# A change to a kernel

A Trainium2 kernel in raw Bass. Each change is traced through the code before it is run; then its result is given, and at the end why.

## The inputs

From the reference program:

~~~python
kernel_name = 'mk_dlrm_tower_d1_rec_r8_baf3f6'
~~~

The reference program's inputs, by name, type and shape:

~~~text
dense_ctx: float32 [512, 16]
ids: int32 [512, 39]
tbl_0: float32 [125000, 16]
tbl_1: float32 [1250, 16]
tbl_2: float32 [125000, 16]
tbl_3: float32 [125000, 16]
tbl_4: float32 [1000, 16]
tbl_5: float32 [1000, 16]
tbl_6: float32 [1000, 16]
tbl_7: float32 [12500, 16]
tbl_8: float32 [125000, 16]
tbl_9: float32 [125000, 16]
tbl_10: float32 [125000, 16]
tbl_11: float32 [1000, 16]
tbl_12: float32 [1250, 16]
tbl_13: float32 [12500, 16]
tbl_14: float32 [125000, 16]
tbl_15: float32 [125000, 16]
tbl_16: float32 [1000, 16]
tbl_17: float32 [1250, 16]
tbl_18: float32 [12500, 16]
tbl_19: float32 [1250, 16]
tbl_20: float32 [1250, 16]
tbl_21: float32 [1250, 16]
tbl_22: float32 [12500, 16]
tbl_23: float32 [125000, 16]
tbl_24: float32 [12500, 16]
tbl_25: float32 [12500, 16]
tbl_26: float32 [1000, 16]
tbl_27: float32 [1250, 16]
tbl_28: float32 [1000, 16]
tbl_29: float32 [12500, 16]
tbl_30: float32 [1000, 16]
tbl_31: float32 [1000, 16]
tbl_32: float32 [125000, 16]
tbl_33: float32 [125000, 16]
tbl_34: float32 [1000, 16]
tbl_35: float32 [1250, 16]
tbl_36: float32 [125000, 16]
tbl_37: float32 [12500, 16]
tbl_38: float32 [12500, 16]
W_top1: float32 [272, 512]
b_top1: float32 [512]
W_top2: float32 [512, 256]
b_top2: float32 [256]
W_top3: float32 [256, 1]
L0_rec_W0: float32 [128, 1521]
L0_rec_W1: float32 [128, 4992]
~~~

## The kernel

This version passes the check below. Parts that the changes do not touch are left out, as marked.

~~~python
from contextlib import ExitStack
import numpy as np
import concourse.bass as bass
from concourse import mybir
F32 = mybir.dt.float32
F32R = mybir.dt.float32r
I32 = mybir.dt.int32
ALU = mybir.AluOpType
ACT = mybir.ActivationFunctionType
P = 128
B, F, D, H = 512, 39, 16, 128
M1, M2, DENSE = 512, 256, 16
TILES = B // P
CB = 512 // D
COLS = P // CB
NG, GB = 4, 8
GF = F + 1
CHUNKS = 6
LEFT = F * (F + 1) // 2 - CHUNKS * P
# ... lines 20 to 27 stand in the diff
def base_fields():
    extra = list(range(LEFT, LEFT + P - 3 * F))
# ... lines 30 to 55 left out
    uses = [("emb", 0), ("base", 0)] if first else [("tr", -1), ("emb", 0), ("base", 0), ("xT", -2)]
# ... lines 57 to 59 left out
T_FIRST, T_LATER, T_END = t_uses(True), t_uses(False), [("tr", -1), ("xT", -2), ("xT", -1)]
BEGIN = -5
# ... lines 62 to 78 stand in the diff
            return ctx.enter_context(nc.sbuf_tensor(name, shape, dt))
        def ps(name, shape):
            return ctx.enter_context(nc.psum_tensor(name, shape, F32))
# ... lines 82 to 89 stand in the diff
        ident_sb = sb("ident_sb", [P, P])
        base_sb = sb("base_sb", [P, 2, 512])
        prod = sb("prod", [P, STEPS, 2, 512])
        prod_hi = sb("prod_hi", [P, STEPS, 2, 512], F32R)
        prod_lo = sb("prod_lo", [P, LAST, 2, 512], F32R)
        w0_hi = sb("w0_hi", [P, CHUNKS + 1, H], F32R)
        w0_lo = sb("w0_lo", [P, CHUNKS, H], F32R)
        w1_sb = sb("w1_sb", [P, F, H])
        x1_sb = sb("x1_sb", [P, 2, 512])
        x1T_hi = sb("x1T_hi", [P, COLS, NG, H], F32R)
        x1T_lo = sb("x1T_lo", [P, COLS, NG, H], F32R)
        e_rows = sb("e_rows", [P, 2, NG, SPLIT])
        e_diag = [sb(f"e_diag{i}", [P, NG, 2, GB, GF], F32R) for i in range(COLS)]
        ones_sb = sb("ones_sb", [P, GB])
        gram_sb = sb("gram_sb", [P, GF, P])
        z1T = sb("z1T", [P, B])
        z2T = sb("z2T", [P, B])
# ... lines 107 to 110 left out
        z_lo = sb("z_lo", [P, 2, E], F32R)
        wt2_sb = sb("wt2_sb", [P, M1 // P, M2])
# ... lines 113 to 119 stand in the diff
        dense3_sb, wt1d3_sb = prod[0:LROWS, LAST, 0, :], prod[0:LROWS, LAST, 1, :]
        wt1_hi, wt1_lo = prod_hi[:, 0, :, :], prod_lo[:, 0, :, :]
# ... lines 122 to 131 left out
        h2_late = x1_sb[:, 1, 0:2 * P].rearrange("p (k n) -> p k n", n=P)
# ... lines 133 to 139 stand in the diff
        h1_ps = [sel_ps[m // 2][:, m % 2, 0:E] for m in range(M1 // P)]
        h2_ps = [x1_ps[:, 0:E], sel_ps[0][:, 0, 0:E]]
        y_ps = sel_ps[0][0:1, 1, :]
        h1_late_ps, h2_late_ps = sel_ps[1][:, 0, :], sel_ps[1][:, 1, 0:M2]
        ids_in = sem("ids_in")
# ... lines 145 to 153 stand in the diff
        w0_ready = sem("w0_ready")
        diag_zero = sem("diag_zero")
        diag_ready = sem("diag_ready")
        emb_hi_done = sem("emb_hi_done")
        emb_lo_done = sem("emb_lo_done")
# ... lines 159 to 172 left out
        z_done = sem("z_done")
        z_taken = sem("z_taken")
# ... lines 175 to 190 left out
        y_done = sem("y_done")
        y_out = sem("y_out")
        block = ctx.enter_context(nc.Block())
        @block.sync
# ... lines 195 to 204 stand in the diff
            sp.dma_start(w1_sb[:, :, :], w1).then_inc(w1_in, 16)
            sp.dma_start(wt1_sb[:, :, :], wt1[0:2 * P, :].rearrange("(k p) n -> p k n", p=P)).then_inc(tower_in, 16)
            sp.dma_start(wt2_sb[:, :, :], wt2.rearrange("(k p) n -> p k n", p=P)).then_inc(tower_in, 16)
            sp.dma_start(wt3_sb[:, :], wt3).then_inc(tower_in, 16)
            sp.dma_start(b1_sb[:, :], b1).then_inc(tower_in, 16)
# ... lines 210 to 251 stand in the diff
                return sel_r[:, c * P:(c + 1) * P]
            def samples(b0, n):
                return embT[:, b0:b0 + n, :].rearrange("p b d -> p (b d)")
# ... lines 255 to 266 stand in the diff
                if q == 3:
                    pe.wait_ge(embT_done, count(tile, 3, 1))
                for k in range(4):
                    mm = nc.tensor.transpose(emb_ps(q)[0:SPLIT, k * P:(k + 1) * P],
                                             emb_split[:, :, 4 * q + k], ident_sb[:, :])
# ... lines 272 to 278 stand in the diff
                t_turn(tile, ("tr", c))
                for g in range(NG):
                    b0 = (c % COLS) * CB + g * GB
# ... lines 282 to 286 left out
            def transpose_x1(tile, c):
                t_turn(tile, ("xT", c))
                pe.wait_ge(x1_taken, count(tile, COLS, c + 1))
                for g in range(NG):
                    mm = nc.tensor.transpose(t_ps[:, g * P:(g + 1) * P], x1_sb[:, c % 2, g * P:(g + 1) * P],
                                             ident_sb[:, :])
# ... lines 293 to 304 stand in the diff
                        mm = nc.tensor.matmul(sel_ps[s % 2][:, a, :], selector(1 + 2 * s + a), column(c),
                                              start=True, stop=True)
                else:
                    mm = nc.tensor.matmul(sel_ps[s % 2][0:LROWS, 0, :], selector(1 + CHUNKS)[:, 0:LROWS],
                                          column(c), start=True, stop=True)
# ... lines 310 to 318 stand in the diff
                    for a in range(2):
                        k = 2 * s + a
                        hi, lo = prod_hi[:, s, a, :], prod_lo[:, s, a, :]
# ... lines 322 to 327 left out
                mm.then_inc(main_done, 1)
            def gram(tile, c, g):
                if g == 0:
# ... lines 331 to 340 stand in the diff
                nc.tensor.matmul(o, x1T_hi[:, c % COLS, g, :], e_hi, start=True, stop=False)
                nc.tensor.matmul(o, x1T_hi[:, c % COLS, g, :], e_lo, start=False, stop=False)
                nc.tensor.matmul(o, x1T_lo[:, c % COLS, g, :], e_hi, start=False, stop=True).then_inc(g_done, 1)
            def layer2(tile, j0, j1):
                if j0 == 0:
                    pe.wait_ge(g_taken, count(tile, SLOTS, 0))
                for j in range(j0, j1):
                    mm = nc.tensor.matmul(z_ps[:, 0:P], w1_sb[:, j, :], gram_sb[:, j, :],
                                          start=(j == 0), stop=(j == F - 1))
                if j1 == F:
                    mm.then_inc(z_done, 1)
# ... lines 352 to 365 left out
            def tower2(m):
# ... lines 367 to 370 left out
                for k in range(M1 // P):
# ... lines 372 to 374 left out
                    mm = nc.tensor.matmul(h2_ps[m], wt2_lo[:, k, cols], h1_hi[:, k, :], start=False,
# ... lines 376 to 382 stand in the diff
                    base_rows(tile, 0)
                    for n in range(3):
                        partners(tile, n)
                for n in steps(tile):
                    c, s = divmod(n, STEPS)
                    if (n + 3 < 0 or not last) and n != -3:
                        partners(tile, n + 3)
                    if n < 0 or not last:
                        main(tile, n)
                    if n == -3 and not last:
                        partners(tile, 0)
                    if n == -4:
                        emb_rows(tile, -1)
                        if not last:
                            for q in range(4):
                                transpose_emb(tile, q)
                    if n == -3 and not last:
                        base_rows(tile, 0)
                    if s == 0 and n >= 0 and not last:
                        base_rows(tile, c + 1)
                    if n in (SLOTS + BEGIN - 1, BEGIN):
                        for g in range(2):
                            gram(tile, *((0, g) if n > 0 else (-4, g + 2)))
                    if n in (-3, -2):
                        for g in range(2):
                            gram(tile, -3, 2 * (n + 3) + g)
                    if 0 <= n < 4 and not first:
                        for i in range(2 * n, 2 * n + 2):
                            gram(tile, i // NG - 2, i % NG)
                    if last and 1 <= n <= M1 // P:
                        tower1(n - 1)
                    if Z_BEGIN <= n < Z_BEGIN + Z_STEPS and not first and not last:
                        j = n - Z_BEGIN
                        layer2(tile, j * F // Z_STEPS, (j + 1) * F // Z_STEPS)
                    if n == -2:
                        transpose_x1(tile, -2)
                    if s == 0 and n >= 0 and not (first and c == 0) and not (last and c > 0):
# ... lines 420 to 437 stand in the diff
                nc.tensor.matmul(o, wt1d3_r[:, cols], dense3_r[:, E:B], start=True, stop=False)
                nc.tensor.matmul(o, wt1_sb[:, 0, cols], z1T[:, E:B], start=False, stop=False)
                mm = nc.tensor.matmul(o, wt1_sb[:, 1, cols], z2T[:, E:B], start=False, stop=True)
            mm.then_inc(h1_late_ps_done, 1)
# ... lines 442 to 455 left out
            mm.then_inc(y_ps_done, 1)
        @block.scalar
        def _(act):
            def copy(o, i):
# ... lines 460 to 469 stand in the diff
                    act.wait_ge(t_full, t_count(tile, ("emb", 0)))
                else:
                    act.wait_ge(emb_turned, count(tile, 3, min(q + 1, 3)))
                done = copy(embT[:, :, 4 * q:4 * q + 4].rearrange("p b d -> p d b"),
                            emb_ps(q)[0:SPLIT, :].rearrange("p (d b) -> p d b", d=4))
# ... lines 475 to 486 stand in the diff
                act.wait_ge(t_full, t_count(tile, ("xT", c)))
                copy(x1T_hi[:, c % COLS, :, :].rearrange("p n h -> p (n h)"), t_ps[:, :]).then_inc(xT_hi_done, 1)
# ... lines 489 to 495 stand in the diff
                else:
                    copy(prod_hi[0:LROWS, s, 0, :], prod[0:LROWS, s, 0, :]).then_inc(hi_done, 1)
            def take_x1(tile, c):
                act.wait_ge(main_done, count(tile, SLOTS, STEPS * (c + 1)))
# ... lines 500 to 514 stand in the diff
                if i == 0:
                    act.wait_ge(tower_in, 5 * 16)
                act.wait_ge(main_done, TILES * SLOTS - 3 + i)
                copy([wt1_hi, wt2_hi][i], [wt1_sb, wt2_sb][i][:, :, :]).then_inc(wt_hi_done, 1)
            def take_h1(m):
                if m == 0:
                    act.wait_ge(main_done, TILES * SLOTS)
                    act.wait_ge(lo_done, TILES * SLOTS)
                act.wait_ge(h1_ps_done, m + 1)
# ... lines 524 to 530 stand in the diff
                        take_embT(tile, q)
                    take_base(tile, 0)
                    products_hi(tile, 0)
                for n in steps(tile):
# ... lines 535 to 570 left out
                    if last and n == 0:
# ... lines 572 to 587 stand in the diff
                relu(h2[:, m, :], h2_ps[m], b2_sb[:, m:m + 1]).then_inc(h2_done, 1)
# ... lines 589 to 591 left out
            act.wait_ge(h2_late_ps_done, 1)
# ... lines 593 to 615 stand in the diff
                    nc.vector.tensor_tensor(prod[:, s, :, :], sel_ps[s % 2][:, :, :], base,
                                            ALU.mult).then_inc(mult_done, 1)
                else:
                    nc.vector.tensor_tensor(prod[0:LROWS, s, 0, :], sel_ps[s % 2][0:LROWS, 0, :],
                                            base_sb[0:LROWS, c % 2, :], ALU.mult).then_inc(mult_done, 1)
# ... lines 621 to 627 stand in the diff
                             prod_hi[:, s, :, :].bitcast(F32)).then_inc(lo_done, 1)
                else:
                    subtract(prod_hi[32:64, s, 0, :], prod[32:64, s, 0, :],
                             prod_hi[32:64, s, 0, :].bitcast(F32)).then_inc(lo_done, 1)
            def take_x1T(tile, c):
                dve.wait_ge(xT_hi_done, count(tile, COLS, c + 1))
                subtract(x1T_lo[:, c % COLS, :, :].rearrange("p n h -> p (n h)"), t_ps[:, :],
# ... lines 635 to 643 stand in the diff
                subtract(z_lo[:, 1, :], z2T[:, 0:E], z_hi[:, 1, :].bitcast(F32)).then_inc(z_ready, 1)
# ... lines 645 to 648 left out
            def h1_low(m):
# ... lines 650 to 656 stand in the diff
                    multiply(tile, 1)
                    products_lo(tile, 0)
                for n in steps(tile):
                    c, s = divmod(n, STEPS)
                    if n + 2 < 0 or not last:
                        multiply(tile, n + 2)
                    if n + 1 < 0 or not last:
                        products_lo(tile, n + 1)
                    if n == BEGIN and not last:
                        split_emb(tile)
                    if n == -1:
                        take_x1T(tile, -2)
                    if s == 1 and n > 0 and not (first and c == 0) and not (last and c > 0):
                        take_x1T(tile, c - 1)
                    if n == Z_BEGIN + Z_STEPS and not first:
                        take_z(tile)
                    if last and n == 0:
                        weights_low(0)
# ... lines 675 to 707 stand in the diff
    partner, left = pair_tables()
    base = base_fields()
    sel = np.zeros((SPLIT, CHUNKS + 2, P), np.float32)
    rows = np.arange(P)
    left_rows = [(r + v, v, w) for r in (0, 32, 64) for v, w in left.items()]
    for s in range(2):
        sel[s * F + np.array(base), 0, rows] = 1
        for c in range(CHUNKS):
# ... lines 716 to 722 stand in the diff
                       + [(p, CHUNKS, i, j) for p, i, j in left_rows]):
        w0a[p, c] = w0[:, i * F + j]
        if i != j:
            w0b[p, c] = w0[:, j * F + i]
    dense, wt1 = np.asarray(inputs["dense_ctx"]), np.asarray(inputs["W_top1"])
    dense3, wt1d3 = np.zeros((LROWS, B), dense.dtype), np.zeros((LROWS, M1), wt1.dtype)
# ... lines 729 to 737 stand in the diff
        "ones_col": (np.arange(P)[:, None] // D == np.arange(GB)[None, :]).astype(np.float32),
# ... lines 739 to 745 left out
        "b1": np.asarray(inputs["b_top1"]).reshape(M1 // P, P).T,
# ... lines 747 to 753 stand in the diff
           for n, a in arrays.items()}
    out = nc.dram_tensor("y_dram", (1, B), F32, kind="ExternalOutput").ap()
    tables = [aps.pop(f"tbl_{f}") for f in range(F)]
    build(nc, tables=tables, out=out, **aps)
    r = run_bass_kernel_spmd(nc, [{f"{n}_dram": a for n, a in arrays.items()}], core_ids=[0])
    return r.results[0]["y_dram"].reshape(B, 1)
~~~

## The check

Each version is built for the chip and then run in the instruction-level simulator with its race detector on. The run must end, and the outputs must be finite and agree with the reference within bounds. A version can fail by a data race, a semaphore race, a deadlock, NaN or inf, wrong values, a read of memory that it has not written, or a refusal by the build. The simulator fills memory that was never written with NaN and refuses most reads of bytes that still belong to an earlier tile. The race detector takes semaphore waits and drains, with what follows from them, as order. Queue order serves between TensorE's matmuls and transposes, except in the row-tile case below; on another engine it does not order a compute instruction's write after an earlier compute instruction's read, whatever the distance. It also counts as data races, when nothing orders them, two engines on one PSUM bank and 32-partition quadrant, reads included; two matmuls from different row tiles of one tiling mode into one bank and quadrant; and two Pool instructions in which different Q7 cores both read or both write the same 16 partitions, the cores being counted from each operand's start partition. A wait on an engine's compute instruction covers its earlier compute instructions. Most reads of SBUF or PSUM bytes last written under another tensor's name are refused, padding included.

## Change 1, to the kernel above

~~~diff
--- before.py
+++ after.py
@@ -20,8 +20,23 @@
 STEPS = 4
 SLOTS = COLS * STEPS
 SPLIT = 2 * F
-PARTS = 3
-PF = F // PARTS
+ROWS_A, ROWS_B = 1000, 1250
+SPAN_A, SPAN_B = 8, 16
+KEYS_A, KEYS_B = ROWS_A // SPAN_A, -(-ROWS_B // SPAN_B)
+SIZES = [125000, 1250, 125000, 125000, 1000, 1000, 1000, 12500, 125000, 125000, 125000, 1000, 1250, 12500,
+         125000, 125000, 1000, 1250, 12500, 1250, 1250, 1250, 12500, 125000, 12500, 12500, 1000, 1250, 1000,
+         12500, 1000, 1000, 125000, 125000, 1000, 1250, 125000, 12500, 12500]
+FIELDS_A = [f for f in range(F) if SIZES[f] == ROWS_A]
+FIELDS_B = [f for f in range(F) if SIZES[f] == ROWS_B]
+ORDER = FIELDS_A + FIELDS_B + [f for f in range(F) if SIZES[f] > ROWS_B]
+NA, NB = len(FIELDS_A), len(FIELDS_B)
+SMALL = NA + NB
+LATE = 4
+B_ROW = 32
+KEY_ROWS = B_ROW + NB
+WA, WB = SPAN_A * D, SPAN_B * D
+PART_ENDS = [SMALL, SMALL + 11, F]
+PARTS = len(PART_ENDS)
 LAST = STEPS - 1
 E = B - P
 LROWS = 96
@@ -62,17 +77,23 @@
 END = 6
 Z_BEGIN, Z_STEPS = 4, 5
 def steps(tile):
-    return range(BEGIN if tile is not None else 0, END if isinstance(tile, int) else SLOTS + BEGIN)
+    return range(BEGIN if tile > 0 else 0, END if tile == TILES else SLOTS + BEGIN)
 def count(tile, per_tile, k):
-    return k if tile is None else tile * per_tile + (per_tile + k)
+    return tile * per_tile + k
 def t_count(tile, use):
-    if tile is None:
+    if tile == 0:
         return T_FIRST.index(use) + 1
+    before = (tile - 1) * len(T_LATER) + len(T_FIRST)
     if use == ("tr", -2):
-        return tile * len(T_LATER) + len(T_FIRST)
-    uses = T_END if isinstance(tile, int) else T_LATER
-    return tile * len(T_LATER) + (len(T_FIRST) + uses.index(use) + 1)
-def build(nc, ids, dense3, sel, ident, ones_col, w0a, w0b, w1, wt1, wt1d3, wt2, wt3, b1, b2, tables, out):
+        return before
+    uses = T_END if tile == TILES else T_LATER
+    return before + uses.index(use) + 1
+def part(p):
+    return (PART_ENDS[p - 1] if p else 0), PART_ENDS[p]
+def looked_up_fields(tile, p):
+    first, end = part(p)
+    return range(max(first, SMALL if tile == 0 else LATE), end)
+def build(nc, ids, keys, small, marks, dense3, sel, ident, ones_col, w0a, w0b, w1, wt1, wt1d3, wt2, wt3, b1, b2, tables, out):
     ctx = ExitStack()
     with ctx:
         def sb(name, shape, dt=F32):
@@ -82,8 +103,7 @@
         def sem(name):
             return ctx.enter_context(nc.semaphore(name))
         ids_sb = sb("ids_sb", [P, TILES * F], I32)
-        idx = sb("idx", [P, F], I32)
-        emb = sb("emb", [P, F * D])
+        emb = sb("emb", [P, TILES, F * D])
         emb_split = sb("emb_split", [P, SPLIT, D])
         embT = sb("embT", [SPLIT, P, D], F32R)
         sel_r = sb("sel_r", [SPLIT, (CHUNKS + 2) * P], F32R)
@@ -113,7 +133,31 @@
         wt3_sb = sb("wt3_sb", [P, M2 // P])
         b1_sb = sb("b1_sb", [P, M1 // P])
         b2_sb = sb("b2_sb", [P, M2 // P])
-        y_sb = sb("y_sb", [1, B])
+        y_sb = e_rows[0:1, :, :, :].rearrange("p c n f -> p (c n f)")[:, 0:B]
+        marks_sb = sb("marks_sb", [P, 2 + SPAN_B])
+        keys_sb = x1_sb[0:KEY_ROWS, 0, :].bitcast(I32)
+        keys_r = embT[0:KEY_ROWS, 0:B // D, :].rearrange("p b d -> p (b d)")
+        rows_r = embT[0:KEY_ROWS, B // D:B // D + 3, :].rearrange("p b d -> p (b d)")
+        place_a = sb("place_a", [P, TILES, NA], I32)
+        place_b = sb("place_b", [P, NB], I32)
+        gram_flat = gram_sb[:, :, :].rearrange("p j b -> p (j b)")
+        prod_hi_flat = prod_hi[:, :, :, :].rearrange("p s a n -> p (s a n)")
+        prod_lo_flat = prod_lo[:, :, :, :].rearrange("p s a n -> p (s a n)")
+        small_sb = gram_flat[0:KEYS_A, 0:NA * WA + NB * WB]
+        picked = gram_flat[:, NA * WA + NB * WB:NA * WA + NB * WB + 1024]
+        masks = gram_flat[:, NA * WA + NB * WB + 1024:]
+        mask_a = masks[:, 0:NA * SPAN_A].rearrange("p (f a) -> p f a", a=SPAN_A)
+        mask_b = masks[:, 128:128 + NB * SPAN_B].rearrange("p (f a) -> p f a", a=SPAN_B)
+        mask_l = masks[:, 256:256 + (TILES - 1) * LATE * SPAN_A].rearrange("p (t f a) -> p t f a", f=LATE, a=SPAN_A)
+        small_hi = prod_hi_flat[0:KEYS_A, 0:NA * WA + NB * WB]
+        small_lo_a = prod_lo_flat[0:KEYS_A, 0:NA * WA]
+        small_lo_b = x1T_hi[0:KEYS_A, :, :, :].rearrange("p c n h -> p (c n h)")
+        x1T_lo_flat = x1T_lo[0:KEYS_A, :, :, :].rearrange("p c n h -> p (c n h)")
+        hot_a = x1T_lo_flat[:, 0:NA * P]
+        hot_b = prod_lo_flat[0:KEYS_B, NA * WA:NA * WA + NB * P]
+        end_a, end_b = NA * P, NA * WA + NB * P
+        hot_l = [x1T_lo_flat[:, end_a:end_a + 2 * (B - P)].rearrange("k (f b) -> k f b", f=2),
+                 prod_lo_flat[0:KEYS_A, end_b:end_b + 2 * (B - P)].rearrange("k (f b) -> k f b", f=2)]
         w0a_sb = prod[:, 0, :, :].rearrange("p a n -> p (a n)")[:, 0:(CHUNKS + 1) * H]
         w0b_sb = prod[:, 1, :, :].rearrange("p a n -> p (a n)")[:, 0:(CHUNKS + 1) * H]
         sel_sb = prod[0:SPLIT, 2, :, :].rearrange("p a n -> p (a n)")
@@ -133,7 +177,8 @@
         sel_ps = [ps(f"sel_ps{i}", [P, 2, 512]) for i in range(2)]
         x1_ps = ps("x1_ps", [P, 512])
         t_ps = ps("t_ps", [P, 512])
-        gz_ps = [ps(f"gz_ps{i}", [P, 512]) for i in range(2)]
+        gz_pair = ps("gz_ps", [P, 2, 512])
+        gz_ps = [gz_pair[:, i, :] for i in range(2)]
         z_ps = gz_ps[1]
         def emb_ps(q):
             return [gz_ps[0], gz_ps[1], t_ps, gz_ps[0]][q]
@@ -145,9 +190,18 @@
         consts_in = sem("consts_in")
         w1_in = sem("w1_in")
         tower_in = sem("tower_in")
-        idx_ready = sem("idx_ready")
-        look_up_begun = sem("look_up_begun")
-        looked_up = [sem(f"looked_up{p}") for p in range(PARTS)]
+        keys_in = sem("keys_in")
+        small_in = sem("small_in")
+        looked_up = [[sem(f"looked_up{t}_{p}") for p in range(PARTS)] for t in range(TILES)]
+        rows_ready = sem("rows_ready")
+        keys_ready = sem("keys_ready")
+        spread_done = sem("spread_done")
+        hot_done = sem("hot_done")
+        small_hi_done = sem("small_hi_done")
+        small_ready = sem("small_ready")
+        found_done = sem("found_done")
+        picked_done = sem("picked_done")
+        small_done = sem("small_done")
         sel_ready = sem("sel_ready")
         w0_sum = sem("w0_sum")
         w0_hi_done = sem("w0_hi_done")
@@ -195,10 +249,12 @@
         def _(sp):
             sp.dma_start(ids_sb[:, :].rearrange("p (t f) -> p t f", f=F),
                          ids.rearrange("(t p) f -> p t f", p=P)).then_inc(ids_in, 16)
+            sp.dma_start(keys_sb, keys).then_inc(keys_in, 16)
+            sp.dma_start(marks_sb[:, :], marks).then_inc(keys_in, 16)
+            sp.dma_start(ident_sb[:, :], ident).then_inc(keys_in, 16)
             sp.dma_start(sel_sb, sel).then_inc(consts_in, 16)
             sp.dma_start(w0a_sb, w0a).then_inc(consts_in, 16)
             sp.dma_start(w0b_sb, w0b).then_inc(consts_in, 16)
-            sp.dma_start(ident_sb[:, :], ident).then_inc(consts_in, 16)
             sp.dma_start(ones_sb[:, :], ones_col).then_inc(consts_in, 16)
             sp.dma_start(dense3_sb, dense3).then_inc(consts_in, 16)
             sp.dma_start(wt1d3_sb, wt1d3).then_inc(consts_in, 16)
@@ -210,42 +266,30 @@
             sp.dma_start(b2_sb[:, :], b2).then_inc(tower_in, 16)
             sp.wait_ge(diag_ready, COLS)
             def diagonals(tile):
-                for c in range(0 if tile is None else -1, 0 if isinstance(tile, int) else COLS - 1):
+                for c in range(-1 if tile > 0 else 0, 0 if tile == TILES else COLS - 1):
                     sp.wait_ge(t_free, t_count(tile, ("tr", c)))
                     for g in range(GB):
                         rows = slice(g * D, (g + 1) * D)
                         sp.dma_start(e_diag[c % COLS][rows, :, :, g, 0:F].bitcast(F32),
                                      e_rows[rows, c % 2, :, :].rearrange("p n (s f) -> p n s f", s=2),
                                      ).then_inc(diag_in[c % COLS], 16)
-            diagonals(None)
-            with sp.Fori(0, TILES - 1) as u:
-                diagonals(u)
-            diagonals(TILES - 1)
+            for t in range(TILES + 1):
+                diagonals(t)
             sp.wait_ge(y_done, 1)
-            sp.dma_start(out, y_sb[:, :]).then_inc(y_out, 16)
+            sp.dma_start(out, y_sb).then_inc(y_out, 16)
             sp.wait_ge(y_out, 16)
         @block.gpsimd
         def _(pool):
             pool.wait_ge(ids_in, 16)
             def look_up(tile):
                 for p in range(PARTS):
-                    if tile is None:
-                        rows_of = ids_sb
-                    else:
-                        rows_of = idx
-                        pool.wait_ge(emb_lo_done, tile * PARTS + (p + 1))
-                        nc.gpsimd.tensor_copy(idx[:, p * PF:(p + 1) * PF],
-                                              ids_sb[:, bass.ds((tile + 1) * F + p * PF, PF)]).then_inc(idx_ready, 1)
-                        pool.wait_ge(idx_ready, tile * PARTS + (p + 1))
-                        pool.sem_inc(look_up_begun, 1)
-                    for f in range(p * PF, (p + 1) * PF):
+                    for f in looked_up_fields(tile, p):
                         pool.indirect_dma_start(
-                            emb[:, f * D:(f + 1) * D], None, tables[f],
-                            bass.IndirectOffsetOnAxis(ap=rows_of[:, f:f + 1], axis=0),
-                        ).then_inc(looked_up[p], 16)
-            look_up(None)
-            with pool.Fori(0, TILES - 1) as u:
-                look_up(u)
+                            emb[:, tile, f * D:(f + 1) * D], None, tables[f],
+                            bass.IndirectOffsetOnAxis(ap=ids_sb[:, tile * F + f:tile * F + f + 1], axis=0),
+                        ).then_inc(looked_up[tile][p], 16)
+            for t in range(TILES):
+                look_up(t)
         @block.tensor
         def _(pe):
             def selector(c):
@@ -255,12 +299,12 @@
             def column(c):
                 return samples(c % COLS * CB, CB)
             def t_turn(tile, use):
-                if tile is not None or use != T_FIRST[0]:
+                if tile > 0 or use != T_FIRST[0]:
                     pe.wait_ge(t_free, t_count(tile, use) - 1)
             def transpose_emb(tile, q):
                 if q == 0:
                     pe.wait_ge(emb_lo_done, count(tile, PARTS, PARTS))
-                if q < 2 and tile is not None:
+                if q < 2 and tile > 0:
                     pe.wait_ge(g_taken, count(tile, SLOTS, -3 * NG - 1 + q))
                 if q == 2:
                     t_turn(tile, ("emb", 0))
@@ -272,7 +316,7 @@
                 mm.then_inc(t_full if q == 2 else emb_turned, 1)
             def base_rows(tile, c):
                 t_turn(tile, ("base", c))
-                if tile is None and c == 0:
+                if tile == 0 and c == 0:
                     pe.wait_ge(embT_done, 3)
                 nc.tensor.matmul(t_ps[:, :], selector(0), column(c), start=True, stop=True).then_inc(t_full, 1)
             def emb_rows(tile, c):
@@ -293,12 +337,12 @@
                 mm.then_inc(t_full, 1)
             def partners(tile, n):
                 c, s = divmod(n, STEPS)
-                if tile is not None or n >= 2:
+                if tile > 0 or n >= 2:
                     pe.wait_ge(mult_done, count(tile, SLOTS, n - 1))
                 if n == 0:
                     pe.wait_ge(t_free, t_count(tile, ("emb", 0)))
                     pe.wait_ge(embT_done, count(tile, 3, 3))
-                    if tile is None:
+                    if tile == 0:
                         pe.wait_ge(sel_ready, 1)
                 if s < LAST:
                     for a in range(2):
@@ -310,9 +354,9 @@
                 mm.then_inc(sel_done, 1)
             def main(tile, n):
                 c, s = divmod(n, STEPS)
-                if tile is None and n == 0:
+                if tile == 0 and n == 0:
                     pe.wait_ge(w0_ready, 1)
-                if s == 0 and (tile is not None or c > 0):
+                if s == 0 and (tile > 0 or c > 0):
                     pe.wait_ge(x1_taken, count(tile, COLS, c))
                 pe.wait_ge(lo_done, count(tile, SLOTS, n + 1))
                 if s < LAST:
@@ -331,10 +375,10 @@
                     if c != -3:
                         pe.wait_ge(t_free, t_count(tile, ("xT", c)))
                     pe.wait_ge(diag_in[c % COLS], count(tile, 16 * GB, 16 * GB if c >= 0 else 0))
-                if tile is not None or g > 1:
+                if tile > 0 or g > 1:
                     pe.wait_ge(g_taken, count(tile, SLOTS, NG * c + g - 1))
-                if tile is not None and (c, g) == (0, 1):
-                    pe.wait_ge(z_taken, 2 * tile + 3)
+                if tile > 0 and (c, g) == (0, 1):
+                    pe.wait_ge(z_taken, 2 * tile)
                 o = gz_ps[g % 2][:, 0:GB * GF]
                 e_hi = e_diag[c % COLS][:, g, 0, :, :].rearrange("p b f -> p (b f)")
                 e_lo = e_diag[c % COLS][:, g, 1, :, :].rearrange("p b f -> p (b f)")
@@ -376,7 +420,7 @@
                                           stop=(k == M1 // P - 1))
                 mm.then_inc(h2_ps_done, 1)
             def do_tile(tile):
-                first, last = tile is None, isinstance(tile, int)
+                first, last = tile == 0, tile == TILES
                 if first:
                     for q in range(4):
                         transpose_emb(tile, q)
@@ -420,18 +464,67 @@
                         transpose_x1(tile, c - 1)
                     if s == 2 and n >= 0 and not last:
                         emb_rows(tile, c)
-            pe.wait_ge(consts_in, 7 * 16)
-            do_tile(None)
+            def spread(row, keys, b0, n, o):
+                nc_keys = rows_r[0:KEY_ROWS, row:row + 1].to_broadcast([KEY_ROWS, keys])
+                return nc.tensor.matmul(o[0:keys, 0:n], nc_keys, keys_r[:, b0:b0 + n], start=True, stop=True)
+            def find_a(one_hot, f, o):
+                cols = slice(f * WA, (f + 1) * WA)
+                nc.tensor.matmul(o, one_hot, small_hi[:, cols], start=True, stop=False)
+                return nc.tensor.matmul(o, one_hot, small_lo_a[:, cols], start=False, stop=True)
+            def find_b(k, o):
+                one_hot = hot_b[:, k * P:(k + 1) * P]
+                hi = small_hi[0:KEYS_B, NA * WA + k * WB:NA * WA + (k + 1) * WB]
+                nc.tensor.matmul(o, one_hot, hi, start=True, stop=False)
+                return nc.tensor.matmul(o, one_hot, small_lo_b[0:KEYS_B, k * WB:(k + 1) * WB], start=False, stop=True)
+            def small_first():
+                pe.wait_ge(rows_ready, 1)
+                pe.wait_ge(keys_ready, 2)
+                for f in range(NA):
+                    o = sel_ps[0][:, f // 4, :] if f < 8 else x1_ps
+                    mm = spread(f, KEYS_A, 0, P, o[:, f % 4 * P:(f % 4 + 1) * P])
+                mm.then_inc(spread_done, 1)
+                for k in range(NB):
+                    mm = spread(B_ROW + k, KEYS_B, 0, P, sel_ps[1][:, k // 4, k % 4 * P:(k % 4 + 1) * P])
+                mm.then_inc(spread_done, 1)
+                pe.wait_ge(hot_done, 2)
+                pe.wait_ge(small_ready, 1)
+                for f in range(NA):
+                    o = gz_ps[f // 4] if f < 8 else t_ps
+                    mm = find_a(hot_a[:, f * P:(f + 1) * P], f, o[:, f % 4 * WA:(f % 4 + 1) * WA])
+                    if f in (7, NA - 1):
+                        mm.then_inc(found_done, 1)
+                pe.wait_ge(hot_done, 3)
+                pe.wait_ge(small_ready, 2)
+                for k in range(NB):
+                    o = sel_ps[k // 4][:, k // 2 % 2, k % 2 * WB:(k % 2 + 1) * WB]
+                    mm = find_b(k, o)
+                    if k % 4 == 3:
+                        mm.then_inc(found_done, 1)
+            def small_later():
+                pe.wait_ge(picked_done, 4)
+                for f in range(LATE):
+                    mm = spread(f, KEYS_A, P, B - P, sel_ps[f // 2][:, f % 2, :])
+                    if f % 2 == 1:
+                        mm.then_inc(spread_done, 1)
+                pe.wait_ge(hot_done, 5)
+                for t in range(1, TILES):
+                    o = [gz_ps[0], gz_ps[1], t_ps][t - 1]
+                    for f in range(LATE):
+                        mm = find_a(hot_l[f // 2][:, f % 2, (t - 1) * P:t * P], f, o[:, f * WA:(f + 1) * WA])
+                    mm.then_inc(found_done, 1)
+            small_first()
+            small_later()
+            pe.wait_ge(picked_done, 4 + TILES - 1)
+            pe.wait_ge(consts_in, 6 * 16)
+            do_tile(0)
             pe.wait_ge(w1_in, 16)
-            with pe.Fori(0, TILES - 1) as u:
-                do_tile(u)
-            end = TILES - 1
-            do_tile(end)
-            layer2(end, 0, F)
+            for t in range(1, TILES + 1):
+                do_tile(t)
+            layer2(TILES, 0, F)
             pe.wait_ge(tower_in, 5 * 16)
             for m in range(M2 // P):
                 tower2(m)
-            pe.wait_ge(z_taken, 2 * TILES + 1)
+            pe.wait_ge(z_taken, 2 * TILES)
             for m in range(M1 // P):
                 o = h1_late_ps[:, m * P:(m + 1) * P]
                 cols = slice(m * P, (m + 1) * P)
@@ -460,10 +553,13 @@
                 return nc.scalar.activation(o, i, ACT.Copy)
             def split_emb(tile):
                 for p in range(PARTS):
-                    act.wait_ge(looked_up[p], count(tile, 16 * PF, 16 * PF))
-                    fields = slice(p * PF, (p + 1) * PF)
-                    copy(emb_split[:, fields, :].bitcast(F32R),
-                         emb[:, p * PF * D:(p + 1) * PF * D].rearrange("p (f d) -> p f d", d=D),
+                    first, end = part(p)
+                    if tile == 0 and p == 0:
+                        act.wait_ge(small_done, 4 + TILES - 1)
+                    if looked_up_fields(tile, p):
+                        act.wait_ge(looked_up[tile][p], 16 * len(looked_up_fields(tile, p)))
+                    copy(emb_split[:, first:end, :].bitcast(F32R),
+                         emb[:, tile, first * D:end * D].rearrange("p (f d) -> p f d", d=D),
                          ).then_inc(emb_hi_done, 1)
             def take_embT(tile, q):
                 if q == 2:
@@ -475,12 +571,12 @@
                 done.then_inc(t_free if q == 2 else embT_done, 1)
             def take_base(tile, c):
                 act.wait_ge(t_full, t_count(tile, ("base", c)))
-                if tile is not None or c >= 2:
+                if tile > 0 or c >= 2:
                     act.wait_ge(mult_done, count(tile, SLOTS, STEPS * (c - 1)))
                 copy(base_sb[:, c % 2, :], t_ps[:, :]).then_inc(t_free, 1)
             def take_emb_rows(tile, c):
                 act.wait_ge(t_full, t_count(tile, ("tr", c)))
-                if tile is not None or c > 1:
+                if tile > 0 or c > 1:
                     act.wait_ge(diag_in[(c - 2) % COLS], count(tile, 16 * GB, 0 if c <= 1 else 16 * GB))
                 copy(e_rows[:, c % 2, :, :].rearrange("p n f -> p (n f)"), t_ps[:, 0:NG * SPLIT]).then_inc(t_free, 1)
             def take_x1T(tile, c):
@@ -489,7 +585,7 @@
             def products_hi(tile, n):
                 s = n % STEPS
                 act.wait_ge(mult_done, count(tile, SLOTS, n + 1))
-                if tile is not None or n >= STEPS:
+                if tile > 0 or n >= STEPS:
                     act.wait_ge(main_done, count(tile, SLOTS, n - STEPS + 1))
                 if s < LAST:
                     copy(prod_hi[:, s, :, :], prod[:, s, :, :]).then_inc(hi_done, 1)
@@ -500,15 +596,15 @@
                 copy(x1_sb[:, c % 2, :], x1_ps[:, :]).then_inc(x1_taken, 1)
             def take_gram(tile, c, g):
                 act.wait_ge(g_done, count(tile, SLOTS, NG * c + g + 1))
-                if c == -4 and g == 0:
-                    act.wait_ge(z_taken, 2 * tile + 1)
+                if c == -4 and g == 0 and tile > 1:
+                    act.wait_ge(z_taken, 2 * (tile - 1))
                 b0 = (c % COLS) * CB + g * GB
                 copy(gram_sb[:, :, b0:b0 + GB].rearrange("p j b -> p b j"),
                      gz_ps[g % 2][:, 0:GB * GF].rearrange("p (b j) -> p b j", b=GB)).then_inc(g_taken, 1)
             def relu(o, i, bias):
                 return nc.scalar.activation(o, i, ACT.Relu, bias=bias)
             def z_high():
-                act.wait_ge(z_taken, 2 * (TILES - 1) + 1)
+                act.wait_ge(z_taken, 2 * (TILES - 1))
                 copy(z_hi[:, 0, :], z1T[:, 0:E])
                 copy(z_hi[:, 1, :], z2T[:, 0:E]).then_inc(z_hi_done, 1)
             def weights_high(i):
@@ -524,7 +620,7 @@
                 relu(h1[:, m, :], h1_ps[m], b1_sb[:, m:m + 1])
                 relu(h1_hi[:, m, :], h1_ps[m], b1_sb[:, m:m + 1]).then_inc(h1_hi_done, 1)
             def do_tile(tile):
-                first, last = tile is None, isinstance(tile, int)
+                first, last = tile == 0, tile == TILES
                 if first:
                     split_emb(tile)
                     for q in range(4):
@@ -572,16 +668,24 @@
                         z_high()
                     if last and 2 <= n < 2 + M1 // P:
                         take_h1(n - 2)
-            act.wait_ge(consts_in, 7 * 16)
+            act.dma_start(small_sb, small).then_inc(small_in, 16)
+            act.wait_ge(keys_in, 3 * 16)
+            copy(rows_r[:, 0:KEY_ROWS], ident_sb[0:KEY_ROWS, 0:KEY_ROWS]).then_inc(rows_ready, 1)
+            act.wait_ge(small_in, 16)
+            copy(small_hi[:, 0:NA * WA], small_sb[:, 0:NA * WA]).then_inc(small_hi_done, 1)
+            copy(small_hi[:, NA * WA:], small_sb[:, NA * WA:]).then_inc(small_hi_done, 1)
+            act.wait_ge(consts_in, 6 * 16)
             copy(dense3_r[:, :], dense3_sb)
             copy(wt1d3_r[:, :], wt1d3_sb).then_inc(dense_hi_done, 1)
             act.wait_ge(w0_sum, 1)
             copy(w0_hi[:, :, :].rearrange("p k h -> p (k h)"), w0a_sb).then_inc(w0_hi_done, 1)
-            do_tile(None)
-            with act.Fori(0, TILES - 1) as u:
-                do_tile(u)
-            end = TILES - 1
-            do_tile(end)
+            for i in range(COLS):
+                for g in range(NG):
+                    zeros = nc.scalar.activation(e_diag[i][:, g, :, :, :].rearrange("p s b f -> p (s b f)"),
+                                                 marks_sb[:, 0:1].to_broadcast([P, 2 * GB * GF]), ACT.Copy, scale=0.0)
+                zeros.then_inc(diag_zero, 1)
+            for t in range(TILES + 1):
+                do_tile(t)
             weights_high(1)
             for m in range(M2 // P):
                 act.wait_ge(h2_ps_done, m + 1)
@@ -593,23 +697,24 @@
             for m in range(M2 // P):
                 relu(h2_late[:, m, :], h2_late_ps[:, m * P:(m + 1) * P], b2_sb[:, m:m + 1]).then_inc(h2_late_done, 1)
             act.wait_ge(y_ps_done, 1)
-            copy(y_sb[:, :], y_ps).then_inc(y_done, 1)
+            copy(y_sb, y_ps).then_inc(y_done, 1)
         @block.vector
         def _(dve):
             def subtract(o, whole, hi):
                 return nc.vector.tensor_tensor(o, whole, hi, ALU.subtract)
             def split_emb(tile):
                 for p in range(PARTS):
+                    first, end = part(p)
                     dve.wait_ge(emb_hi_done, count(tile, PARTS, p + 1))
-                    subtract(emb_split[:, F + p * PF:F + (p + 1) * PF, :],
-                             emb[:, p * PF * D:(p + 1) * PF * D].rearrange("p (f d) -> p f d", d=D),
-                             emb_split[:, p * PF:(p + 1) * PF, :]).then_inc(emb_lo_done, 1)
+                    subtract(emb_split[:, F + first:F + end, :],
+                             emb[:, tile, first * D:end * D].rearrange("p (f d) -> p f d", d=D),
+                             emb_split[:, first:end, :]).then_inc(emb_lo_done, 1)
             def multiply(tile, n):
                 c, s = divmod(n, STEPS)
                 dve.wait_ge(sel_done, count(tile, SLOTS, n + 1))
                 if s == 0:
                     dve.wait_ge(t_free, t_count(tile, ("base", c)))
-                if tile is not None or n >= STEPS:
+                if tile > 0 or n >= STEPS:
                     dve.wait_ge(hi_done, count(tile, SLOTS, n - STEPS + 1))
                 if s < LAST:
                     base = base_sb[:, c % 2, :].unsqueeze(1).to_broadcast([P, 2, 512])
@@ -621,7 +726,7 @@
             def products_lo(tile, n):
                 s = n % STEPS
                 dve.wait_ge(hi_done, count(tile, SLOTS, n + 1))
-                if tile is not None or n >= STEPS:
+                if tile > 0 or n >= STEPS:
                     dve.wait_ge(main_done, count(tile, SLOTS, n - STEPS + 1))
                 if s < LAST:
                     subtract(prod_lo[:, s, :, :], prod[:, s, :, :],
@@ -635,9 +740,10 @@
                          x1T_hi[:, c % COLS, :, :].rearrange("p n h -> p (n h)").bitcast(F32)).then_inc(t_free, 1)
             def take_z(tile):
                 dve.wait_ge(g_taken, count(tile, SLOTS, 0))
-                nc.vector.tensor_copy(z1T[:, bass.ds(tile * P, P)], gram_sb[:, F, :]).then_inc(z_taken, 1)
-                dve.wait_ge(z_done, tile + 1)
-                nc.vector.tensor_copy(z2T[:, bass.ds(tile * P, P)], z_ps[:, 0:P]).then_inc(z_taken, 1)
+                done = slice((tile - 1) * P, tile * P)
+                nc.vector.tensor_copy(z1T[:, done], gram_sb[:, F, :]).then_inc(z_taken, 1)
+                dve.wait_ge(z_done, tile)
+                nc.vector.tensor_copy(z2T[:, done], z_ps[:, 0:P]).then_inc(z_taken, 1)
             def z_low():
                 dve.wait_ge(z_hi_done, 1)
                 subtract(z_lo[:, 0, :], z1T[:, 0:E], z_hi[:, 0, :].bitcast(F32))
@@ -650,7 +756,7 @@
                 dve.wait_ge(h1_hi_done, m + 1)
                 subtract(h1_lo[:, m, :], h1[:, m, :], h1_hi[:, m, :].bitcast(F32)).then_inc(h1_lo_done, 1)
             def do_tile(tile):
-                first, last = tile is None, isinstance(tile, int)
+                first, last = tile == 0, tile == TILES
                 if first:
                     split_emb(tile)
                     multiply(tile, 0)
@@ -675,33 +781,116 @@
                         z_low()
                     if last and 2 <= n < 2 + M1 // P:
                         h1_low(n - 2)
-            for i in range(COLS):
-                nc.vector.memset(e_diag[i][:, :, :, :, :].bitcast(F32), 0.0).then_inc(diag_zero, 1)
-            dve.wait_ge(consts_in, 7 * 16)
+            def equal(o, i, mark):
+                return nc.vector.tensor_scalar(o, i, mark, None, ALU.is_equal)
+            def mask(o, places, n, span):
+                a = places.unsqueeze(2).to_broadcast([P, n, span])
+                b = marks_sb[:, 2:2 + span].unsqueeze(1).to_broadcast([P, n, span])
+                return nc.vector.tensor_tensor(o, a, b, ALU.is_equal)
+            def pick(o, found, masks, n, span):
+                keep = picked[:, 0:n * span * D]
+                nc.vector.tensor_tensor(keep.rearrange("p (k d) -> p k d", d=D), found,
+                                        masks.unsqueeze(2).to_broadcast([P, n * span, D]), ALU.mult
+                                        ).then_inc(picked_done, 1)
+            def gather(o, n, span, k):
+                dve.wait_ge(picked_done, k)
+                keep = picked[:, 0:n * span * D].rearrange("p (f a d) -> p f d a", f=n, d=D)
+                nc.vector.tensor_reduce(o, keep, mybir.AxisListType.X, ALU.add).then_inc(small_done, 1)
+            def keys():
+                dve.wait_ge(keys_in, 3 * 16)
+                nc.vector.tensor_scalar(keys_sb[0:B_ROW, :], keys_sb[0:B_ROW, :], -SPAN_A, None, ALU.bitwise_and)
+                nc.vector.tensor_scalar(keys_sb[B_ROW:KEY_ROWS, :], keys_sb[B_ROW:KEY_ROWS, :], -SPAN_B, None,
+                                        ALU.bitwise_and).then_inc(keys_ready, 1)
+                dve.wait_ge(keys_ready, 1)
+                nc.vector.tensor_copy(keys_r[:, :], keys_sb).then_inc(keys_ready, 1)
+            def places():
+                dve.wait_ge(ids_in, 16)
+                by_tile = ids_sb[:, :].rearrange("p (t f) -> p t f", f=F)
+                nc.vector.tensor_scalar(place_a[:, :, :], by_tile[:, :, 0:NA], SPAN_A - 1, None, ALU.bitwise_and)
+                nc.vector.tensor_scalar(place_b[:, :], by_tile[:, 0, NA:SMALL], SPAN_B - 1, None,
+                                        ALU.bitwise_and).then_inc(keys_ready, 1)
+                dve.wait_ge(keys_ready, 3)
+                mask(mask_a[:, :, :], place_a[:, 0, :], NA, SPAN_A)
+                mask(mask_b[:, :, :], place_b[:, :], NB, SPAN_B)
+                for t in range(1, TILES):
+                    m = mask(mask_l[:, t - 1, :, :], place_a[:, t, 0:LATE], LATE, SPAN_A)
+                m.then_inc(keys_ready, 1)
+            def hot_first():
+                dve.wait_ge(spread_done, 1)
+                equal(hot_a[:, 0:8 * P], sel_ps[0][0:KEYS_A, :, :].rearrange("k a n -> k (a n)"),
+                      marks_sb[0:KEYS_A, 0:1]).then_inc(hot_done, 1)
+                equal(hot_a[:, 8 * P:], x1_ps[0:KEYS_A, 0:(NA - 8) * P], marks_sb[0:KEYS_A, 0:1]).then_inc(hot_done, 1)
+                dve.wait_ge(spread_done, 2)
+                equal(hot_b, sel_ps[1][0:KEYS_B, :, :].rearrange("k a n -> k (a n)"),
+                      marks_sb[0:KEYS_B, 1:2]).then_inc(hot_done, 1)
+            def small_low(i):
+                cols = [slice(0, NA * WA), slice(NA * WA, NA * WA + NB * WB)][i]
+                dve.wait_ge(small_hi_done, i + 1)
+                subtract([small_lo_a, small_lo_b][i], small_sb[:, cols], small_hi[:, cols].bitcast(F32)).then_inc(small_ready, 1)
+            def pick_first():
+                def fields(f, n):
+                    return emb[:, 0, f * D:(f + n) * D].rearrange("p (f d) -> p f d", d=D)
+                def masks_of(m, f, n):
+                    return m[:, f:f + n, :].rearrange("p f a -> p (f a)")
+                def by_place(x):
+                    return x.rearrange("p (k d) -> p k d", d=D)
+                dve.wait_ge(keys_ready, 4)
+                dve.wait_ge(found_done, 1)
+                pick(None, by_place(gz_pair[:, :, :].rearrange("p a n -> p (a n)")), masks_of(mask_a, 0, 8), 8, SPAN_A)
+                gather(fields(0, 8), 8, SPAN_A, 1)
+                dve.wait_ge(found_done, 2)
+                dve.wait_ge(small_done, 1)
+                pick(None, by_place(t_ps[:, 0:(NA - 8) * WA]), masks_of(mask_a, 8, NA - 8), NA - 8, SPAN_A)
+                gather(fields(8, NA - 8), NA - 8, SPAN_A, 2)
+                for i in range(2):
+                    dve.wait_ge(found_done, 3 + i)
+                    dve.wait_ge(small_done, 2 + i)
+                    pick(None, by_place(sel_ps[i][:, :, :].rearrange("p a n -> p (a n)")),
+                         masks_of(mask_b, 4 * i, 4), 4, SPAN_B)
+                    gather(fields(NA + 4 * i, 4), 4, SPAN_B, 3 + i)
+            def hot_later():
+                for i in range(2):
+                    dve.wait_ge(spread_done, 3 + i)
+                    equal(hot_l[i], sel_ps[i][0:KEYS_A, :, 0:B - P],
+                          marks_sb[0:KEYS_A, 0:1]).then_inc(hot_done, 1)
+            def pick_later():
+                for t in range(1, TILES):
+                    dve.wait_ge(found_done, 4 + t)
+                    dve.wait_ge(small_done, 3 + t)
+                    found = [gz_ps[0], gz_ps[1], t_ps[:, :]][t - 1]
+                    pick(None, found.rearrange("p (k d) -> p k d", d=D),
+                         mask_l[:, t - 1, :, :].rearrange("p f a -> p (f a)"), LATE, SPAN_A)
+                    gather(emb[:, t, 0:LATE * D].rearrange("p (f d) -> p f d", d=D), LATE, SPAN_A, 4 + t)
+            keys()
+            places()
+            hot_first()
+            small_low(0)
+            small_low(1)
+            pick_first()
+            hot_later()
+            pick_later()
+            dve.wait_ge(consts_in, 6 * 16)
             nc.vector.tensor_copy(sel_r[:, :], sel_sb).then_inc(sel_ready, 1)
             nc.vector.tensor_tensor(w0a_sb, w0a_sb, w0b_sb, ALU.add).then_inc(w0_sum, 1)
             dve.wait_ge(dense_hi_done, 1)
             subtract(dense3_r[32:64, :], dense3_sb[32:64, :], dense3_r[32:64, :].bitcast(F32))
             subtract(wt1d3_r[64:96, :], wt1d3_sb[64:96, :],
                      wt1d3_r[64:96, :].bitcast(F32)).then_inc(dense_ready, 1)
+            dve.wait_ge(w0_hi_done, 1)
+            n = CHUNKS * H
+            subtract(w0_lo[:, :, :].rearrange("p k h -> p (k h)"), w0a_sb[:, 0:n],
+                     w0_hi[:, 0:CHUNKS, :].rearrange("p k h -> p (k h)").bitcast(F32))
+            subtract(w0_hi[64:96, CHUNKS, :], w0a_sb[64:96, n:n + H],
+                     w0_hi[64:96, CHUNKS, :].bitcast(F32)).then_inc(w0_ready, 1)
             dve.wait_ge(diag_zero, COLS)
             for i in range(COLS):
                 for g in range(NG):
                     last = nc.vector.tensor_copy(e_diag[i][:, g, 0, :, F], ones_sb[:, :])
                 last.then_inc(diag_ready, 1)
-            dve.wait_ge(w0_hi_done, 1)
-            n = CHUNKS * H
-            subtract(w0_lo[:, :, :].rearrange("p k h -> p (k h)"), w0a_sb[:, 0:n],
-                     w0_hi[:, 0:CHUNKS, :].rearrange("p k h -> p (k h)").bitcast(F32)).then_inc(z_taken, 1)
-            subtract(w0_hi[64:96, CHUNKS, :], w0a_sb[64:96, n:n + H],
-                     w0_hi[64:96, CHUNKS, :].bitcast(F32)).then_inc(w0_ready, 1)
-            do_tile(None)
-            with dve.Fori(0, TILES - 1) as u:
-                do_tile(u)
-            end = TILES - 1
-            do_tile(end)
+            for t in range(TILES + 1):
+                do_tile(t)
             weights_low(1)
-            take_z(end)
+            take_z(TILES)
 def kernel(**inputs):
     import concourse.bacc as bacc
     from concourse.bass_utils import run_bass_kernel_spmd
@@ -716,7 +905,7 @@
             sel[s * F + np.array(partner[c]), 1 + c, rows] = 1
         for p, _, w in left_rows:
             sel[s * F + w, 1 + CHUNKS, p] = 1
-    w0 = np.asarray(inputs["L0_rec_W0"])
+    w0 = np.asarray(inputs["L0_rec_W0"]).reshape(H, F, F)[:, ORDER][:, :, ORDER].reshape(H, F * F)
     w0a = np.zeros((P, CHUNKS + 1, H), w0.dtype)
     w0b = np.zeros((P, CHUNKS + 1, H), w0.dtype)
     for p, c, i, j in ([(p, c, base[p], partner[c][p]) for c in range(CHUNKS) for p in range(P)]
@@ -729,9 +918,27 @@
     for r in (0, 32, 64):
         dense3[r:r + DENSE] = dense.T
         wt1d3[r:r + DENSE] = wt1[2 * P:]
-    w1 = np.asarray(inputs["L0_rec_W1"]).reshape(H, H, F).transpose(1, 2, 0)
+    w1 = np.asarray(inputs["L0_rec_W1"]).reshape(H, H, F)[:, :, ORDER].transpose(1, 2, 0)
+    ids = np.asarray(inputs["ids"])[:, ORDER]
+    keys = np.zeros((KEY_ROWS, B), ids.dtype)
+    keys[0:NA], keys[B_ROW:] = ids[:, 0:NA].T, ids[:, NA:SMALL].T
+    small = np.zeros((KEYS_A, NA * WA + NB * WB), np.float32)
+    for i, f in enumerate(ORDER[0:SMALL]):
+        table = np.asarray(inputs[f"tbl_{f}"])
+        if i < NA:
+            small[:, i * WA:(i + 1) * WA] = table.reshape(KEYS_A, WA)
+        else:
+            padded = np.zeros((KEYS_B * SPAN_B, D), table.dtype)
+            padded[0:ROWS_B] = table
+            at = NA * WA + (i - NA) * WB
+            small[0:KEYS_B, at:at + WB] = padded.reshape(KEYS_B, WB)
+    marks = np.zeros((P, 2 + SPAN_B), np.float32)
+    marks[:, 0], marks[:, 1], marks[:, 2:] = SPAN_A * np.arange(P), SPAN_B * np.arange(P), np.arange(SPAN_B)
     arrays = {
-        "ids": np.asarray(inputs["ids"]),
+        "ids": ids,
+        "keys": keys,
+        "small": small,
+        "marks": marks,
         "dense3": dense3,
         "sel": sel.reshape(SPLIT, -1),
         "ident": np.eye(P, dtype=np.float32),
@@ -747,7 +954,7 @@
         "b2": np.asarray(inputs["b_top2"]).reshape(M2 // P, P).T,
     }
     for f in range(F):
-        arrays[f"tbl_{f}"] = np.asarray(inputs[f"tbl_{f}"])
+        arrays[f"tbl_{f}"] = np.asarray(inputs[f"tbl_{ORDER[f]}"])
     arrays = {n: np.ascontiguousarray(a) for n, a in arrays.items()}
     nc = bacc.Bacc("TRN2", target_bir_lowering=False, num_devices=1)
     aps = {n: nc.dram_tensor(f"{n}_dram", a.shape, mybir.dt.from_np(a.dtype), kind="ExternalInput").ap()
~~~

### Trace

1. Hunks in order.
   - Constants: `ORDER`, parts 18/29/39.
   - Tile numbering goes from None/u/end to 0..4.
   - Buffers: `idx` goes, `emb` gains a tile dimension, `y_sb` moves into `e_rows`. Scratch views go on `x1_sb`, `embT`, `gram_sb`, `prod_hi`, `prod_lo`, `x1T_hi`, `x1T_lo`.
   - `gz_pair` is one two-bank tensor.
   - Semaphores: nine for the small-table stage, `keys_in`, `small_in`, and twelve `looked_up`.
   - SP: new loads, `consts_in` falls to six DMAs. Pool: unrolled look-ups with no waits.
   - PE: `small_first`, `small_later`. ACT: `small` load, splits, zeroing of `e_diag`. DVE: keys, masks, picks; the `z_taken` baseline increment goes.
   - Host: permuted ids and weights, packed tables.

2. Constants. Size 1000 occurs at 4,5,6,11,16,26,28,30,31,34, so NA=10. Size 1250 occurs at 1,12,17,19,20,21,27,35, so NB=8. SMALL=18, KEY_ROWS=40, KEYS_A=125, KEYS_B=79, WA=128, WB=256.

3. Do the views fit?
   - `gram_flat` has 40*128=5120 words: small 3328, picked to 4352, masks 768 (mask_l ends at 352).
   - `prod_hi_flat` has 4096 and needs 3328.
   - `prod_lo_flat` has 3072: 1280, hot_b to 2304, hot_l[1] to exactly 3072.
   - `x1T_lo` has 2048: 1280+768, exact. `x1T_hi` 2048 = 8*256.
   - `y_sb` takes 512 of 624.

   All fit.

4. SBUF total in bytes per partition.
   - ids 624, emb 9984, emb_split 4992, embT 8192, sel_r 4096, ident 512, base 4096: 32496.
   - prod 16384, prod_hi 16384, prod_lo 12288: 77552. w0 3584+3072: 84208. w1 19968: 104176.
   - x1 4096, x1T 16384, e_rows 2496: 127152. e_diag 40960: 168112. ones 32, gram 20480: 188624. z1T and z2T 4096: 192720.
   - z_lo 3072, wt2 4096, small vectors 32, marks 72, places 192: 200184.
   - Four declaring lines are omitted. If they hold `wt1_sb`, `z_hi`, `dense3_r`, `wt1d3_r` at 4096+3072+2048+2048, the total is 211448.

   The Trainium skill's SBUF page leaves about 208 KiB after the descriptor scratch. Keeping `y_sb` separate would have overflowed this estimate; the alias gives about 1,300 bytes of room. It fits, with the omitted lines as the uncertainty.

5. Renumbering. Old `u` equals new tile-1, so `count` gives tile*per+k, the same value, and `t_count` likewise. The `z_taken` baseline of 1 is gone. The gram wait 2u+3 becomes 2*tile+1, minus 1, hence `2 * tile`. `take_gram` 2u+1 becomes 2(tile-1), skipped at tile 1 where it would be 0. `z_high` 6 and the final 8 agree with two increments per `take_z` over four calls. `z_done` uses tile. Closed.

6. Keys. DVE waits `keys_in` 48, all three DMAs. It masks rows 0:32 and 32:40 in place, waits `keys_ready` 1, and the copy gives 2. PE waits `rows_ready` 1 and `keys_ready` 2. Stationary `rows_r[:, row]` is an identity column broadcast, so each output partition holds that key row. Values are multiples of 8 up to 992 or 16 up to 1248, which survive the reduced format. Rows 10..31 are host zeros. `ident_sb` reaches PE through ACT's wait. Both dtypes are int32 for the bitwise op, whose immediate is raw bits on VectorE.

7. First spreads. Fields 0..7 fill `sel_ps[0]`, 8..9 `x1_ps`, B `sel_ps[1]`. After `spread_done` 1 DVE reads `sel_ps[0]` while PE writes `sel_ps[1]`: separate banks. Marks 8p and 16p make one-hots. `hot_done` reaches 2, then 3. PE waits 2 before A finds and 3 before writing `sel_ps` again, so no bank is shared.

8. Finds. `small_hi_done` 1,2 lead to `small_ready` 1,2. A outputs go to gz banks and `t_ps`. Each start/stop pair closes before the next opens in that bank, so cleared bits harm no open sum. `found_done`: f=7 gives 1, f=9 gives 2, k=3 gives 3, k=7 gives 4. DVE reading `sel_ps[0]` meets PE writing only `sel_ps[1]`. All row tiles start at row 0.

9. Picks. The first has n*span*D = 8*8*16 = 1024, laid out (f,a,d) as the host packs it. Only one operand is in PSUM. `gather(k)` waits `picked_done` k and each next pick waits `small_done`, ordering both read-after-write and overwrite. A: 1,2; B: 3,4; later t=1..3: 5,6,7. The wait `found_done` 4+t matches one increment per t.

10. `small_later`. It waits `picked_done` 4, so DVE has left gz, t and sel. Spreads of 384 columns give `spread_done` 3,4; DVE makes `hot_done` 4,5; PE waits 5. Finds use gz0, gz1, t for t=1,2,3 while DVE reads the earlier bank. PE then waits `picked_done` 7 before `do_tile(0)`. No cycle: ACT supplies rows and `small_hi` before it waits on `w0_sum`.

11. Do scratch views race with their real owners?
    - ACT writes `embT` after PE transposes, which follow the spreads.
    - `prod_hi` is written after `mult_done`, itself behind PE's `sel_done` and so behind the finds.
    - `x1T` and `x1_sb` are written later still.
    - `gram_sb` is overwritten by ACT after its `small_done` 7, covering DVE's reads of picked and masks and, through `small_ready`'s engine, the small split.

    Every case has a wait chain.

12. DVE reads `w0a_sb` in prod, then `multiply` writes prod on the same queue. Queue order is not enough. `split_emb(0)` increments `emb_lo_done` after those subtractions, PE waits for 3, and `multiply` waits for `sel_done`. Ordered.

13. Look-ups. Tile 0: p0 is empty, then 11 and 10. Later tiles have 14, 11, 10. ACT waits 16*len on a semaphore of its own per tile and part. Tile 0 part 0 waits `small_done` 7, which also covers fields 0..3 of later tiles. The removed `emb_lo_done` wait guarded reuse that no longer occurs, and the removed `idx_ready` wait ordered the look-ups after the copy into `idx`, which is gone. A Pool queue of 126 indirect DMAs is deeper; the descriptor-overflow warning concerns the carveout, and no printed line shows a bound being crossed.

14. `e_diag`: ACT writes 4*2*8*40 elements in four pieces from finite marks scaled by 0, then `diag_zero`. DVE waits 4, writes column F, and SP waits `diag_ready` 4. `w0_sum` precedes this on ACT, and DVE waits `w0_hi_done` first, so there is no cycle.

15. `y_sb` on `e_rows`. The last diagonals DMA (tile 4, c=-1) reads `e_rows`. The gram for c=-1 waits `diag_in[3]` 512 = 4*128, and y follows it through PE. Ordered.

16. Host. ids, tables, both axes of W0 and the field axis of W1 use `ORDER`. Padded B rows are never selected. The hi/lo find reproduces each entry to near fp32. Values hold.

17. Forecast: pass. The riskiest access is the reuse of `gram_sb` as picked and mask space, closed by `act.wait_ge(small_done, 4 + TILES - 1)`. The residual risks are the narrow SBUF margin, the broadcast stationary operand and the depth of the Pool queue.

Verdict before the run: it passes the check (chance of passing: 81 in 100).

### Result

The version passed the check. It also gave the right result on a Trainium2 chip.

## Why change 1 passed

A near version failed with a data race:

~~~text
PsumBankConflict: PSUM bank conflict (core 0): DVE READ(sel_ps1) and the earlier PE WRITE(sel_ps1) both use PSUM bank 2, partitions 0-31, and nothing orders them: the earlier instruction is PE instruction #12 and engine DVE is only synchronized with PE instructions through #10.
Prior Instruction I-612 :  PE Matmult out=[dt.float32@sel_ps1_set+384:[[1024, 79], [1, 128]]] in=[dt.float32r@embT_set:[[2048, 40], [1, 128]], dt.float32r@embT_set+545:[[2048, 40], [0, 79]]] start_tensor_calc=True stop_tensor_calc=True tile_size=(64, 128) tile_position=(0, 0) 
[cut]
~~~

From that version to this one (the hunks that bear on the fault; 5 others are left out):

~~~diff
--- before.py
+++ after.py
@@ -478,12 +481,9 @@
                 pe.wait_ge(keys_ready, 2)
                 for f in range(NA):
-                    i, at = divmod(f, 8)
-                    o = sel_ps[i][:, at // 4, at % 4 * P:(at % 4 + 1) * P]
-                    mm = spread(f, KEYS_A, 0, P, o)
+                    o = sel_ps[0][:, f // 4, :] if f < 8 else x1_ps
+                    mm = spread(f, KEYS_A, 0, P, o[:, f % 4 * P:(f % 4 + 1) * P])
                 mm.then_inc(spread_done, 1)
                 for k in range(NB):
-                    i, at = divmod(NA + k, 8)
-                    o = sel_ps[i][:, at // 4, at % 4 * P:(at % 4 + 1) * P] if i < 2 else x1_ps[:, at * P:(at + 1) * P]
-                    mm = spread(B_ROW + k, KEYS_B, 0, P, o)
+                    mm = spread(B_ROW + k, KEYS_B, 0, P, sel_ps[1][:, k // 4, k % 4 * P:(k % 4 + 1) * P])
                 mm.then_inc(spread_done, 1)
                 pe.wait_ge(hot_done, 2)
@@ -818,13 +818,9 @@
             def hot_first():
                 dve.wait_ge(spread_done, 1)
-                equal(hot[:, 0:8, :].rearrange("k f b -> k (f b)"), sel_ps[0][0:KEYS_A, :, :].rearrange("k a n -> k (a n)"),
+                equal(hot_a[:, 0:8 * P], sel_ps[0][0:KEYS_A, :, :].rearrange("k a n -> k (a n)"),
                       marks_sb[0:KEYS_A, 0:1]).then_inc(hot_done, 1)
-                equal(hot[:, 8:NA, :].rearrange("k f b -> k (f b)"), sel_ps[1][0:KEYS_A, 0, 0:(NA - 8) * P],
-                      marks_sb[0:KEYS_A, 0:1]).then_inc(hot_done, 1)
+                equal(hot_a[:, 8 * P:], x1_ps[0:KEYS_A, 0:(NA - 8) * P], marks_sb[0:KEYS_A, 0:1]).then_inc(hot_done, 1)
                 dve.wait_ge(spread_done, 2)
-                b = sel_ps[1][0:KEYS_B, :, :].rearrange("k a n -> k (a n)")
-                equal(hot[0:KEYS_B, NA:16, :].rearrange("k f b -> k (f b)"), b[:, (NA - 8) * P:],
-                      marks_sb[0:KEYS_B, 1:2]).then_inc(hot_done, 1)
-                equal(hot_b.rearrange("k f b -> k (f b)"), x1_ps[0:KEYS_B, 0:(SMALL - 16) * P],
+                equal(hot_b, sel_ps[1][0:KEYS_B, :, :].rearrange("k a n -> k (a n)"),
                       marks_sb[0:KEYS_B, 1:2]).then_inc(hot_done, 1)
             def small_low(i):
~~~

The easiest place to break was the first handoff from PE to DVE. `spread_done` reaches 1 after ten A spreads, and PE goes straight on to eight B spreads with no wait. The code keeps this right with `o = sel_ps[0][:, f // 4, :] if f < 8 else x1_ps`, while every B spread goes to `sel_ps[1]`. DVE therefore reads `sel_ps[0]` and `x1_ps` while PE writes two other banks, and it reads `sel_ps[1]` only after `dve.wait_ge(spread_done, 2)`. PE reuses `sel_ps` only after `pe.wait_ge(hot_done, 3)`.

The near version put A fields 8 and 9 in the first bank of `sel_ps[1]` and let the B spreads fill the rest. PE #12 is the second B spread: its output is `sel_ps1_set+384`, 79 partitions, and its operand at 545 is 512+33, row `B_ROW + 1`. DVE was ordered only through #10, the last A spread. The reader is the A comparison on `sel_ps[1][0:KEYS_A, 0, 0:(NA - 8) * P]`, which sat before the wait for 2.

The columns were disjoint, but the deciding rule is per bank and 32-partition quadrant. The message applies it, and the Trainium skill's PSUM page says such overlap raises `PSUM_COLLISION` and can corrupt data. The near version on a chip: not run.

The trace in hindsight. The forecast was right. Step 7 decided it: A spreads and B spreads share no bank, and `hot_done` 3 guards the reuse. Steps 8 and 10 close the later bank handoffs in the same way. The recounts agree: 10 and 8 small fields, `x1T_lo` filled to 2048, `prod_lo_flat` to 3072, 126 look-ups, and 512 on `diag_in[3]`. Step 4's total of 211448 bytes rested on left-out lines; the build and chip run settle that the kernel fits, not that total. They also settle the doubts about the broadcast stationary operand and the Pool queue depth for this kernel. Step 17 named `gram_sb` scratch as the riskiest access; the near version's failure was at step 7's handoff instead.

To carry over. When one semaphore value releases part of a run of matmuls to a reader and TensorE goes on without a wait, list the PSUM banks of the released and the continuing outputs. A shared bank and quadrant is a conflict even with disjoint columns.
